# A change to a kernel

A Trainium2 kernel in raw Bass. Each change is traced through the code before it is run; then its result is given, and at the end why.

## The inputs

From the reference program:

~~~python
kernel_name = 'mk_flamingo_gated_d1_seqx_r4_b667d5'
~~~

The reference program's inputs, by name, type and shape:

~~~text
x: float32 [4, 512, 256]
ctx_1024: float32 [4, 1601, 256]
itok_BxS_0_511: int32 [4, 512]
g_xattn: float32 [1]
g_ffn: float32 [1]
L0_xattn_Wq: float32 [256, 256]
L0_xattn_Wkv: float32 [512, 256]
L0_xattn_Wo: float32 [256, 256]
L0_ffn_gate_w: float32 [8, 256]
L0_ffn_w1: float32 [8, 256, 1024]
L0_ffn_b1: float32 [8, 1024]
L0_ffn_w2: float32 [8, 1024, 256]
L0_ffn_b2: float32 [8, 256]
~~~

## The kernel

This version passes the check below. Parts that the changes do not touch are left out, as marked.

~~~python
from contextlib import ExitStack, nullcontext
import concourse.bass as bass
from concourse import mybir
P = 128
F32 = mybir.dt.float32
F16 = mybir.dt.float16
BF16 = mybir.dt.bfloat16
I32 = mybir.dt.int32
U8 = mybir.dt.uint8
U32 = mybir.dt.uint32
ALU = mybir.AluOpType
ACT = mybir.ActivationFunctionType
AX_X = mybir.AxisListType.X
HEADS, WIN, TOP_K = 16, 4, 2
EPS = 1e-5
MASKED = -3.0e38
X_SCALE, W_SCALE, H_SCALE = 64.0, 64.0, 4.0
W_UNSCALE = 1.0 / (H_SCALE * W_SCALE) / W_SCALE
def flamingo_layer(nc, x, ctx_in, seg, g_xattn, g_ffn, Wq, Wkv, Wo, gate_w, w1, b1, w2, b2, out):
    B, S, D = x.shape
    CTX = ctx_in.shape[1]
    E, _, F = w1.shape
    T = B * S // P
    TPB = S // P
    HD = D // HEADS
    KC = D // P
    FC = F // P
    NT = T * TOP_K + E - 1
    FULL = T * TOP_K
    N_TOK = B * S
    CHUNKS = CTX // P
    CTX_ROWS = CTX + WIN - 1
    SLOTS, HOME = 8, 4
    LATE = T - 4
    UNITS = 4 * E
    UC = KC * F // 2
    assert TPB == 4 and KC == 2 and FC == 8 and T == 16 and UNITS == 2 * T and D == 256
    XD = D + E
    b2_split = nc.dram_tensor("b2_split", (2, E, D), F16).ap()
    xd = nc.dram_tensor("tokens_split", (N_TOK, XD), F32).ap()
    kv_near = [nc.dram_tensor(f"near_rows_{b}", (P, 2 * D), F32).ap() for b in range(B)]
    kv_all = nc.dram_tensor("all_rows", (B * CTX_ROWS, 2 * D), F32).ap()
# ... lines 43 to 51 left out
    with ExitStack() as ctx:
        def sb(name, shape, dt):
            return ctx.enter_context(nc.sbuf_tensor(name, shape, dt))
        def sem(name):
            return ctx.enter_context(nc.semaphore(name))
# ... lines 57 to 59 left out
        WT = sb("WT", [P, 2, KC, D], F32)
# ... lines 61 to 75 left out
        ones16 = sb("ones16", [P, P], F16)
# ... lines 77 to 79 left out
        twice = sb("twice", [P, P, 2], F16)
# ... lines 81 to 112 left out
        prob = sb("prob", [P, 2, WIN, HEADS], F32)
# ... lines 114 to 135 left out
        def over(i, *dims, spare=spare):
            names = " ".join("abc"[:len(dims)])
            n = 1
            for d in dims:
                n *= d
            return spare[:, i:i + n].rearrange(f"p ({names}) -> p {names}", **dict(zip("abc", dims)))
# ... lines 142 to 195 left out
        xT = [sel0_16[:, 2176 + 512 * i:2688 + 512 * i].rearrange("p (a c) -> p a c", a=4) for i in range(2)]
# ... lines 197 to 202 left out
        ps = ctx.enter_context(nc.psum_tensor("ps", [P, 8, 512], F32))
# ... lines 204 to 222 left out
        ps_x16 = ps[:, 0, :].bitcast(F16)
# ... lines 224 to 238 left out
        def wait(eng, name, value):
            if not isinstance(value, int) or value > 0:
                eng.wait_ge(s[name], value)
        def slot(u):
            c = u % SLOTS
            if c < HOME:
                return sel[:, c, :, :]
            spot = 16 + 2 * (c - HOME)
            return w_parts[:, spot:spot + 2, :, :].rearrange("p u a c -> p (u a c)").bitcast(F32)\
                .rearrange("p (j c) -> p j c", j=WIN)
        def tiles_in(t, *lags):
            return [0 <= t + lag < T for lag in lags]
        def expert_steps(step, lead, lag):
            for q in range(-lead, NT + lag):
                step(q, q % 4, lambda d: 0 <= q + d < NT)
        def turned_at(u):
            return ps_x2T[:, 0:256] if u < LATE else ps_late[0][:, 0:256]
        def logits_at(u):
            return ps_logit[:, 0:E] if u < LATE else ps_late[1][:, 0:E]
        def norm_call(u):
            return u // 2 if u < LATE else u - LATE // 2
        def tile_count(eng):
            return eng.value_load(tiles_i[0:1, 0:1], min_val=FULL, max_val=NT)
        def filled(eng, tiles, q):
            return eng.If(tiles > q) if q >= FULL else nullcontext()
        def at(v):
            return slice(v, v + 1) if isinstance(v, int) else bass.ds(v, 1)
        def spread_mid(ap, n):
            return ap.rearrange("p (o c) -> p o c", o=1).to_broadcast([P, n, ap.shape[1]])
        def place(v):
            return w_parts[:, at(v), :, :].rearrange("p u a c -> p (u a c)").bitcast(F32)
        def part(v, a):
            return w_parts[:, at(v), a, :].rearrange("p u c -> p (u c)")
        def unit_places(eng, places, u):
            rank, j = u // 4, u % 4
            if j == 0:
                places[:] = [eng.value_load(order_i[0:1, r:r + 1], min_val=1, max_val=E) if r else 0
                             for r in (rank, rank + 1)]
            before_, own = places
            return own * 4 + (j - 2), before_ * 4 + j if j < 2 else own * 4 + (j - 4)
        def flag(eng):
            eng.wait_ge(s["seg_flag"], 1)
            return eng.value_load(general_i[0:1, 0:1], min_val=0, max_val=1)
        def weights_in(eng, t):
            e, k = t // 2, t % 2
            rows = (w1_rows, w2_rows)[k]
            n = (D, F)[k]
            dst = w_parts[:, 2 * t + 2:2 * t + 4, :, :].rearrange("p u a c -> p (u a c)").bitcast(F32)\
                .rearrange("p (k n) -> p k n", k=n // P)
            eng.dma_start(dst, rows[e * n:e * n + n, :].rearrange("(k p) n -> p k n", p=P)).then_inc(s[f"w_in{k}"], 16)
# ... lines 289 to 295 left out
            def tokens_in(b):
                sp.dma_start(xs[:, TPB * b:TPB * b + TPB, :], x_v[:, TPB * b:TPB * b + TPB, :]).then_inc(s[f"x_in{b}"], 16)
            tokens_in(1)
            def chunk(n, done, src, dst):
                sp.dma_start(ctx_g, ctx_rows[bass.ds(src, P), :]).then_inc(s["g_ctx"], 16)
                sp.wait_ge(s["g_kv"], n + 1)
                sp.dma_start(kv_all[bass.ds(dst, P), :], kv_g).then_inc(s["g_stored"], 16)
                wait(sp, "g_stored", done * 16 + 16)
                sp.sem_inc(s["unused"], 1)
# ... lines 305 to 325 left out
            def step(t):
                now, added = tiles_in(t, 0, -2)
                if now and t % 2 == 0 and t < 14:
                    sp.wait_ge(s["kprod"], t + 1)
                    weights_in(sp, t // 2)
                if t == 1:
                    sp.wait_ge(s["b2_hi_ok"], 1)
                    sp.wait_ge(s["b2_lo_ok"], 2)
                    sp.dma_start(b2_split[0], b2_hi[:, :]).then_inc(s["b2_split_out"], 16)
                    sp.dma_start(b2_split[1], b2_lo[:, :]).then_inc(s["b2_split_out"], 16)
                if t == T + 1:
                    sp.wait_ge(s["aT_ps"], T)
                    weights_in(sp, 10)
                if added:
                    sp.wait_ge(s["x1_ok"], t - 1)
                    sp.dma_start(out_v[t - 2], xs[:, t - 2, :]).then_inc(s["out_in"], 16)
                if t == 13:
                    for b in range(B):
                        sp.wait_ge(s[f"kv_out{b}"], 16)
                    sp.wait_ge(s["wT_ok"], 2)
                    sp.wait_ge(s["sel_in7"], 32)
                    for u in range(11, T):
                        weights_in(sp, u)
                if 14 <= t <= T:
                    sp.wait_ge(s["aT_ps"], t - 1)
                    weights_in(sp, t - 7)
# ... lines 352 to 365 left out
        def _(pool):
            pool.memset(ident[:, :], 0.0).then_inc(s["consts"], 1)
            pool.memset(not_ahead[:, :], 0.0).then_inc(s["consts"], 1)
            pool.memset(ones16[:, :], 1.0).then_inc(s["consts"], 1)
            pool.memset(half[:, :], -0.5).then_inc(s["consts"], 1)
            pool.memset(sixteen[:, :], 16.0).then_inc(s["consts"], 1)
# ... lines 372 to 384 left out
            pool.affine_select(out=far_ahead[:, :], in_=far_ahead[:, :], compare_op=ALU.not_equal, fill=4096.0, base=0,
                               pattern=[[-1, P]], channel_multiplier=1).then_inc(s["consts"], 1)
            def first_norms(n, some):
                pool.wait_ge(s["aggr1"], some.stop)
                pool.tensor_scalar(rstd1[:, some], mv1[:, some, 1], EPS, None, ALU.add).then_inc(s["var1"], 1)
                pool.wait_ge(s["var1"], 2 * n - 1)
                pool.tensor_tensor(rstd1[:, some], rstd1[:, some], half[:, some], ALU.pow).then_inc(s["rstd1_ok"], 1)
                pool.wait_ge(s["rstd1_ok"], n)
                pool.tensor_tensor(shift1[:, some], mv1[:, some, 0], rstd1[:, some], ALU.mult).then_inc(s["var1"], 1)
                pool.wait_ge(s["var1"], 2 * n)
                pool.tensor_scalar(shift1[:, some], shift1[:, some], -1.0, None, ALU.mult).then_inc(s["shift1_ok"], 1)
            first_norms(1, slice(0, TPB))
            pool.wait_ge(s["win_ok"], 1)
            general = flag(pool)
            with pool.If(general > 0):
                pool.wait_ge(s["g_stored"], 16 * B * (CHUNKS + WIN))
            def values(u):
                pool.wait_ge(s["prob_ok"], u + 1)
                heads = HEADS if u < T - 1 else HEADS // 2
                v = slot(u)[:, :, D:D + heads * HD].rearrange("p j (h d) -> p j h d", d=HD)
                pr = prob[:, u % 2, :, 0:heads].rearrange("p j (h o) -> p j h o", o=1)\
                    .to_broadcast([P, WIN, heads, HD])
                pool.tensor_tensor(v, v, pr, ALU.mult).then_inc(s["v_ok"], 1)
            def norms(u, n):
                some, i = slice(u % 4, u % 4 + n), norm_call(u)
                pool.wait_ge(s["aggr2"], u + n)
                wait(pool, "x2_ok", u + n - 4)
                pool.tensor_scalar(var2[:, 0:n], mv2[:, some, 1], EPS, X_SCALE ** -2, ALU.add, ALU.mult)\
                    .then_inc(s["var2_ok"], 1)
                pool.wait_ge(s["var2_ok"], i + 1)
                pool.tensor_tensor(rstd2[:, some], var2[:, 0:n], half[:, 0:n], ALU.pow).then_inc(s["rstd2_ok"], 1)
                pool.wait_ge(s["rstd2_ok"], i + 1)
                for c in range(some.start, some.stop):
                    last = pool.tensor_scalar(shift2[:, c:c + 1], mv2[:, c:c + 1, 0], rstd2[:, c:c + 1], -1.0, ALU.mult,
                                              ALU.mult)
                last.then_inc(s["shift2_ok"], 1)
            def gather(u):
                if u % TPB == 0:
                    pool.wait_ge(s[f"kv_out{u // TPB}"], 16)
                wait(pool, "aT_ps", u - SLOTS + 1)
                window = slot(u).rearrange("p j c -> p (j c)")
                with pool.If(general < 1):
                    pool.indirect_dma_start(window, None, kv_near[u // TPB],
                                            bass.IndirectOffsetOnAxis(win_near[:, u:u + 1], 0))\
                        .then_inc(s[f"sel_in{u % SLOTS}"], 16)
                with pool.Else():
                    pool.indirect_dma_start(window, None, kv_all,
                                            bass.IndirectOffsetOnAxis(win_all[:, u:u + 1], 0))\
                        .then_inc(s[f"sel_in{u % SLOTS}"], 16)
            def remainder(u):
                n, m = u % 2, u % 3
                pool.wait_ge(s["x2hi_ok"], u + 1)
                pool.tensor_tensor(xsplit[:, m, D:2 * D], x2[:, n, :], xsplit[:, m, 0:D], ALU.subtract)\
                    .then_inc(s["xsplit_ok"], 1)
            for u in range(2):
                gather(u)
            first_norms(2, slice(TPB, T))
            for u in range(2, 4):
                gather(u)
            pool.wait_ge(s["b2_hi_ok"], 1)
            pool.tensor_scalar(b2_raw[:, :], b2_raw[:, :], 16.0, None, ALU.mult).then_inc(s["b2_lo_ok"], 1)
            pool.wait_ge(s["b2_lo_ok"], 1)
            pool.tensor_tensor(b2_lo[:, :], b2_raw[:, :], b2_hi[:, :], ALU.subtract).then_inc(s["b2_lo_ok"], 1)
            for t in range(T - 1):
                if t >= 1:
                    values(t - 1)
                if t >= 4 and t % 2 == 0:
                    norms(t - 4, 2)
                if t + 4 < T:
                    gather(t + 4)
                if t >= 4:
                    remainder(t - 4)
            values(T - 2)
            norms(T - 4, 1)
            remainder(T - 5)
            values(T - 1)
            norms(T - 3, 1)
            remainder(T - 4)
            norms(T - 2, 1)
            remainder(T - 3)
            norms(T - 1, 1)
            remainder(T - 2)
# ... lines 467 to 473 left out
            tiles = []
            def moe(q, k, live):
                if live(1):
                    if q == -1:
                        pool.wait_ge(s["rt"], RT_LIST)
                        tiles.append(tile_count(pool))
                    with filled(pool, tiles[0] if tiles else None, q + 1):
                        e = pool.value_load(tile_e[0:1, at(q + 1)], min_val=0, max_val=E - 1)
                        pool.wait_ge(s["xT_ps"], q + 2)
                        pool.tensor_tensor(slot_w[:, at(q + 1)], xg[(k + 1) % 4][:, bass.ds(e + D, 1)], valid[:, at(q + 1)],
                                           ALU.mult).then_inc(s["slot_w_ok"], 1)
                if live(4):
                    with filled(pool, tiles[0] if tiles else None, q + 4):
                        wait(pool, "slot_w_ok", q + 1)
                        pool.indirect_dma_start(xg[k], None, xd, bass.IndirectOffsetOnAxis(slot_row[:, at(q + 4)], 0))\
                            .then_inc(s[f"gathered{k}"], 16)
                if live(-1):
                    if q == 1:
                        pool.wait_ge(s["out_in"], 16 * T)
                    with filled(pool, tiles[0] if tiles else None, q - 1):
                        wait(pool, "scattered", q * 16 - 16)
                        pool.wait_ge(s["y_ok"], q)
                        pool.indirect_dma_start(out_rows, bass.IndirectOffsetOnAxis(slot_row[:, at(q - 1)], 0),
                                                y_sb[(k + 3) % 4], None, compute_op=ALU.add).then_inc(s["scattered"], 16)
# ... lines 498 to 501 left out
        def _(act):
# ... lines 503 to 517 left out
            def chunk(n):
                act.wait_ge(s["g_ctxT_ps"], n + 1)
                act.activation(ctxT_g.rearrange("p k c -> p (k c)"), ps[:, 6, 0:256], ACT.Copy).then_inc(s["g_ctxT"], 1)
                act.wait_ge(s["g_kv_ps"], n + 1)
                act.activation(kv_g, ps[:, 5, :], ACT.Copy).then_inc(s["g_kv"], 1)
# ... lines 523 to 527 left out
            def first_x(u):
                act.wait_ge(s["shift1_ok"], 1 if u < TPB else 2)
                wait(act, "xnT_ps", u - 1)
                act.activation(xn[:, u % 2, :], xs[:, u, :], ACT.Identity, scale=rstd1[:, u:u + 1],
                               bias=shift1[:, u:u + 1]).then_inc(s["xn_ok"], 1)
            def first_turned(u):
                act.wait_ge(s["xnT_ps"], u + 1)
                wait(act, "q_ps", u)
                act.activation(xnT[:, :, :].rearrange("p k c -> p (k c)"), ps_t[:, 0:256], ACT.Copy)\
                    .then_inc(s["xnT_ok"], 1)
            def exponentials(t):
                act.wait_ge(s["shifted"], t + 1)
                act.activation(weight[t % 2].rearrange("p j h -> p (j h)"),
                               score[t % 2].rearrange("p j h -> p (j h)"), ACT.Exp,
                               scale=float(HD) ** -0.5).then_inc(s["exped"], 1)
            def attended(u):
                act.wait_ge(s["aT_ps"], u + 1)
                wait(act, "o_ps", u)
                act.activation(aT[:, :, :].rearrange("p k c -> p (k c)"), ps_a[:, 0:256], ACT.Copy)\
                    .then_inc(s["aT_ok"], 1)
            def second_x(u):
                n, c = u % 2, u % 4
                act.wait_ge(s["shift2_ok"], norm_call(u) + 1)
                wait(act, "x2T_ps", u - 1)
                wait(act, "xsplit_ok", u - 1)
                act.activation(x2[:, n, :], xs[:, u, :], ACT.Identity, scale=rstd2[:, c:c + 1],
                               bias=shift2[:, c:c + 1]).then_inc(s["x2_ok"], 1)
            def first_half(u):
                act.wait_ge(s["x2_ok"], u + 1)
                wait(act, f"xd_out{u % 3}", 16 * (u // 3))
                act.activation(xsplit[:, u % 3, 0:D], x2[:, u % 2, :], ACT.Copy).then_inc(s["x2hi_ok"], 1)
            def token_out(u):
                act.wait_ge(s["xsplit_ok"], u + 1)
                act.dma_start(xd_v[u][:, 0:D], xsplit[:, u % 3, :].bitcast(F32)).then_inc(s[f"xd_out{u % 3}"], 16)
            def second_turned(u):
                act.wait_ge(s["x2T_ps"], u + 1)
                wait(act, "logit_ps", u)
                act.activation(x2T[:, :, :].rearrange("p k c -> p (k c)"), turned_at(u), ACT.Copy).then_inc(s["x2T_ok"], 1)
            def logits_kept(u):
                act.wait_ge(s["logit_ps"], u + 1)
                act.activation(logit[:, u, :], logits_at(u), ACT.Copy, scale=1.0 / X_SCALE).then_inc(s["logit_ok"], 1)
# ... lines 569 to 600 left out
                if t + 2 < T:
                    first_turned(t + 2)
                if t >= 5:
                    logits_kept(t - 5)
                if t >= 4:
                    second_turned(t - 4)
            token_out(T - 6)
            logits_kept(T - 6)
            second_x(T - 5)
            first_half(T - 5)
            exponentials(T - 1)
            attended(T - 2)
            second_turned(T - 5)
            second_x(T - 4)
            first_half(T - 4)
            token_out(T - 5)
            attended(T - 1)
            logits_kept(T - 5)
            second_turned(T - 4)
# ... lines 620 to 624 left out
            logits_kept(T - 4)
            second_x(T - 2)
            second_turned(T - 3)
            token_out(T - 3)
            logits_kept(T - 3)
            second_turned(T - 2)
            logits_kept(T - 2)
            second_x(T - 1)
            second_turned(T - 1)
            logits_kept(T - 1)
            for u in (T - 2, T - 1):
                first_half(u)
            act.wait_ge(s["rt"], RT_SHIFT_LATE)
            act.activation(r_ex[:, LATE:T, :], r_tmp[:, LATE:T, :], ACT.Exp).then_inc(s["rt_exp"], 1)
# ... lines 639 to 659 left out
            def split_weights(u):
                raw, to = unit_places(act, places, u)
                wait(act, "w_lo_ok", u - 1)
                act.activation(part(to, 0), place(raw), ACT.Copy, scale=W_SCALE).then_inc(s["w_hi_ok"], 1)
            act.wait_ge(s["rt"], RT_ORDER)
            for k in range(2):
                act.wait_ge(s[f"w_in{k}"], 16 * E)
            for u in range(2):
                split_weights(u)
            def moe(q, k, live):
                if live(0):
                    n = k % 2
                    with filled(act, tiles, q):
                        e = act.value_load(tile_e[0:1, at(q)], min_val=0, max_val=E - 1)
                        biases = b1T[:, bass.ds(e * FC, FC)]
                        for c in range(FC):
                            if c % 4 == 0:
                                act.wait_ge(s["h_ps"], q * 2 + (c // 4 + 1))
                                wait(act, "hlo_ok", q * 2 - 4 + (c // 4 + 1))
                            act.activation(h32[n][:, c * P:c * P + P], ps_h[n][:, c * P:c * P + P], ACT.Silu,
                                           bias=biases[:, c:c + 1], scale=1.0 / (X_SCALE * W_SCALE))\
                                .then_inc(s["silu_ok"], 1)
                if q < UNITS - 4:
                    split_weights(q + 4)
                if q == 0:
                    act.wait_ge(s["from_ps"], 1)
                    act.activation(e_from[:, :], ps_from[0:E, 0:1], ACT.Copy).then_inc(s["from_ok"], 1)
                    act.wait_ge(s["from_ok"], 1)
                    act.activation(e_prev[:, :], ones16[0:E, :], ACT.Copy, scale=e_from[:, 0:1]).then_inc(s["prev_ok"], 1)
# ... lines 689 to 692 left out
        def _(pe):
# ... lines 694 to 698 left out
            def context_turn(b, bank, first):
                for c in range(KC):
                    mm = pe.transpose(ps[:, bank, first + c * P:first + c * P + P], ctx0[:, b, c * P:c * P + P], ident[:, :])
                return mm
# ... lines 703 to 741 left out
            def query(u):
                if u == 0:
                    pe.wait_ge(s["wT_ok"], 1)
                pe.wait_ge(s["xnT_ok"], u + 1)
                wait(pe, "kprod", u - 1)
                for c in range(KC):
                    mm = pe.matmul(ps_q[u % 2][:, 0:D], xnT[:, c, :], WqT[:, c, :], start=(c == 0), stop=(c == KC - 1))
                mm.then_inc(s["q_ps"], 1)
            def first_turn(u):
                pe.wait_ge(s["xn_ok"], u + 1)
                wait(pe, "xnT_ok", u)
                for c in range(KC):
                    mm = pe.transpose(ps_t[:, c * P:c * P + P], xn[:, u % 2, c * P:c * P + P], ident[:, :])
                mm.then_inc(s["xnT_ps"], 1)
            def values(u):
                wait(pe, "aT_ok", u)
                if u == T - 1:
                    pe.wait_ge(s["v_ok_dve"], 1)
                for c in range(KC) if u < T - 1 else (1, 0):
                    if u < T - 1 or c == 0:
                        pe.wait_ge(s["v_ok"], u + 1)
                    for j in range(WIN):
                        mm = pe.matmul(ps_a[:, c * P:c * P + P], slot(u)[:, j, D + c * P:D + c * P + P],
                                       ident[:, :], start=(j == 0), stop=(j == WIN - 1))
                mm.then_inc(s["aT_ps"], 1)
            def outputs(u):
                pe.wait_ge(s["aT_ok"], u + 1)
                wait(pe, "x1_ok", u)
                for c in range(KC):
                    mm = pe.matmul(ps_o[:, 0:D], aT[:, c, :], WoT[:, c, :], start=(c == 0), stop=(c == KC - 1))
                mm.then_inc(s["o_ps"], 1)
            def second_turn(u):
                pe.wait_ge(s["x2_ok"], u + 1)
                if u < LATE:
                    wait(pe, "logit_ok", u)
                elif u == LATE:
                    pe.wait_ge(s["xnT_ok"], T)
                else:
                    pe.wait_ge(s["x2T_ok"], u)
                for c in range(KC):
                    mm = pe.transpose(turned_at(u)[:, c * P:c * P + P], x2[:, u % 2, c * P:c * P + P], ident[:, :])
                mm.then_inc(s["x2T_ps"], 1)
            def logits(u):
                pe.wait_ge(s["x2T_ok"], u + 1)
                if u == LATE:
                    pe.wait_ge(s["kprod"], T - 1)
                elif u > LATE:
                    pe.wait_ge(s["logit_ok"], u)
                for c in range(KC):
                    mm = pe.matmul(logits_at(u), x2T[:, c, :], gateT[:, c, :], start=(c == 0), stop=(c == KC - 1))
                mm.then_inc(s["logit_ps"], 1)
# ... lines 793 to 816 left out
                    first_turn(t + 2)
                if t >= 5:
                    logits(t - 5)
                outputs(t - 1)
                if t >= 4:
                    second_turn(t - 4)
            logits(T - 6)
            values(T - 2)
            second_turn(T - 5)
            outputs(T - 2)
            values(T - 1)
            second_turn(T - 4)
            logits(T - 5)
            outputs(T - 1)
            logits(T - 4)
            second_turn(T - 3)
            logits(T - 3)
            second_turn(T - 2)
            logits(T - 2)
            second_turn(T - 1)
            logits(T - 1)
            pe.wait_ge(s["rt"], RT_CUM)
            last = r_cum[:, :, T - 1:T].rearrange("p e o -> p (e o)")
            pe.matmul(ps_members, ones16[:, :], last, start=True, stop=True).then_inc(s["rt_ps"], 1)
            pe.matmul(ps_row, ones16[:, :], last, start=True, stop=False)
            pe.matmul(ps_row, far_ahead[:, :], r_m16[:, 0, :], start=False, stop=False)
            pe.matmul(ps_row, ident16[:, :], row16[:, :], start=False, stop=True).then_inc(s["row_ps"], 1)
            pe.matmul(ps_base, not_ahead[:, :], r_m16[:, :, :], start=True, stop=False)
            pe.matmul(ps_base, ones16[:, :], r_cum[:, :, :].rearrange("p e t -> p t e"), start=False, stop=True)\
                .then_inc(s["rt_ps"], 1)
            def spin(n):
                for _ in range(n):
                    pe.matmul(ps[:, 5, 0:2 * P], ones16[:, :], twice[:, :, :], start=True, stop=True)
            spin(16)
            pe.wait_ge(s["rt"], RT_FIRST)
            pe.matmul(ps_span[0:E, 0:1], r_first[0:1, :], ident[0:1, 0:1], start=True, stop=True)
            pe.matmul(ps_span[0:E, 1:2], r_first[0:1, :], ident[0:1, 0:1], start=True, stop=False)
            pe.matmul(ps_span[0:E, 1:2], r_tf[0:1, :], ident[0:1, 0:1], start=False, stop=True).then_inc(s["span_ps"], 1)
            def rows_into_list(first, last):
                for n in range(first, last):
                    mm = pe.matmul(ps_list[:, 1:NT + 1], row_hot[:, n // 2, :, n % 2], col_tok[:, n // 2, :, n % 2],
                                   start=(n == 0), stop=(n == 2 * T - 1))
                return mm
# ... lines 860 to 873 left out
            pe.wait_ge(s["pad_ok"], 1)
            pe.matmul(ps_tile[:, 0:NT], e_pad[:, :], e_new[:, :], start=True, stop=True).then_inc(s["tile_ps"], 1)
            pe.wait_ge(s["rt"], RT_ROWS + 2)
            rows_into_list(16, 24)
            spin(1)
            pe.wait_ge(s["rt"], RT_ROWS + 3)
            rows_into_list(24, 2 * T).then_inc(s["list_ps"], 1)
            spin(24)
            pe.wait_ge(s["rt"], RT_LIST)
            tiles = tile_count(pe)
            before_of = [pe.alloc_register(f"before_{n}") for n in range(8)]
            expert_of = [pe.alloc_register(f"expert_{n}") for n in range(8)]
            w_bytes = w_parts[:, :, :, :].rearrange("p u a c -> p (u a c)").bitcast(U8)
            def block_byte(register, top):
                return pe.snap(pe.snap(register, min_val=0, max_val=top) * (4 * 2 * UC * 2))
            def weights_at(first, unit, part, column, n):
                return w_bytes[:, bass.ds(first + (((unit * 2 + part) * UC + column) * 2), n * 2)].bitcast(F16)
            def up_chunk(q, n, c, first):
                products = []
                for kc in range(KC):
                    hi = weights_at(first, kc, 0, c * P, P)
                    lo = weights_at(first, kc, 1, c * P, P)
                    products += [(hi, xT[n][:, kc, :]), (hi, xT[n][:, KC + kc, :]), (lo, xT[n][:, kc, :])]
                for i, (w, xx) in enumerate(products):
                    mm = pe.matmul(ps_h[n][:, c * P:c * P + P], w, xx, start=(i == 0), stop=(i == len(products) - 1))
                if c % 4 == 3:
                    mm.then_inc(s["h_ps"], 1)
            def down_chunk(q, n, c, first, e):
                both = weights_at(first, KC + c // 4, 0, c % 4 * D, 2 * UC).rearrange("p (a c) -> p a c", a=2)[:, :, 0:D]
                rhi = weights_at(first, KC + c // 4, 0, c % 4 * D, D)
                hi, lo = h_hi[n][:, c * P:c * P + P], h_lo[n][:, c * P:c * P + P]
                sides = ps_y[n].rearrange("p (a c) -> p a c", a=2)
                if c < FC - 1:
                    pe.matmul(sides, hi, both, start=(c == 0), stop=False)
                    if c == 0:
                        pe.matmul(ps_y[n][:, 0:D], sixteen[:, :], b2_of(e), start=False, stop=False)
                    mm = pe.matmul(ps_y[n][:, 0:D], lo, rhi, start=False, stop=False)
                    if c == FC // 2 - 1:
                        mm.then_inc(s["y_half"], 1)
                else:
                    pe.matmul(ps_y[n][:, 0:D], lo, rhi, start=False, stop=False)
                    pe.matmul(sides, hi, both, start=False, stop=True).then_inc(s["y_ps"], 1)
            def turn(q):
                pe.wait_ge(s[f"gathered{q % 4}"], 16 * (q // 4 + 1))
                for h in range(4):
                    mm = pe.transpose(ps_x16[:, h * P:h * P + P], xg16[q % 4][:, h * P:h * P + P], ident16[:, :])
                mm.then_inc(s["xT_ps"], 1)
            b2_bytes = b2_rows[:, :].bitcast(U8)
            def b2_of(register):
                return b2_bytes[:, bass.ds(pe.snap(pe.snap(register, min_val=0, max_val=E - 1) * (D * 2)), D * 2)]\
                    .bitcast(F16)
            def registers_for(t):
                n, some = t % 8, slice(t, min(t + 4, NT))
                count = some.stop - some.start
                pe.reg_load(before_of[n:n + count], tile_p[0:1, some])
                pe.reg_load(expert_of[n:n + count], tile_e[0:1, some])
            def moe(q, k, live):
                n = (k + 1) % 2
                if q == -2:
                    registers_for(0)
                if q == 0:
                    pe.wait_ge(s["rt"], RT_PREV)
                    pe.matmul(ps_from[0:E, 0:1], r_prev[0:1, :], ident[0:1, 0:1], start=True, stop=True)\
                        .then_inc(s["from_ps"], 1)
                if q == 2:
                    pe.wait_ge(s["prev_ok"], 1)
                    pe.matmul(ps_prev[:, 0:NT], e_prev[:, :], e_own[:, :], start=True, stop=True)\
                        .then_inc(s["prev_ps"], 1)
                if q == 1:
                    pe.wait_ge(s["b2_rows_in"], 16)
                if k == 3 and q < FULL - 4:
                    pe.wait_ge(s["w_lo_ok"], q + 3)
                if k == 1 and 0 < q < FULL:
                    pe.wait_ge(s["w_lo_ok"], q + 3)
                up, down = before_of[(q + 1) % 8], expert_of[(q - 1) % 8]
                if q + 1 >= FULL:
                    with filled(pe, tiles, q - 1):
                        first = block_byte(down, E - 1)
                        pe.wait_ge(s["hlo_ok"], q * 2)
                        for c in range(FC):
                            down_chunk(q - 1, n, c, first, down)
                    if live(2):
                        with filled(pe, tiles, q + 2):
                            turn(q + 2)
                    if live(1):
                        with filled(pe, tiles, q + 1):
                            first = block_byte(up, E)
                            pe.wait_ge(s["xT_ok"], q + 2)
                            for c in range(FC):
                                up_chunk(q + 1, n, c, first)
                else:
                    if live(1):
                        up_first = block_byte(up, E)
                        pe.wait_ge(s["xT_ok"], q + 2)
                    if live(-1):
                        down_first = block_byte(down, E - 1)
                    for c in range(FC):
                        if c % 4 == 0:
                            wait(pe, "hlo_ok", q * 2 - 1 + c // 4)
                        if live(1):
                            up_chunk(q + 1, n, c, up_first)
                        if live(-1):
                            down_chunk(q - 1, n, c, down_first, down)
                        if live(2) and c == TURN_AT:
                            with filled(pe, tiles, q + 2):
                                turn(q + 2)
                if k == 2 and live(2):
                    if q == 2:
                        pe.wait_ge(s["rt"], RT_PLACES)
                    registers_for(q + 2)
            expert_steps(moe, 2, 1)
        @block.vector
        def _(dve):
            v = nc.vector
            dve.wait_ge(s["consts"], 11)
            v.tensor_copy(ident16[:, :], ident[:, :]).then_inc(s["cast_consts"], 1)
            v.tensor_copy(iota[:, :], iota_i[:, :]).then_inc(s["cast_consts"], 1)
# ... lines 991 to 1007 left out
            dve.wait_ge(s["seg_f"], 1)
            v.tensor_reduce(seg_top[:, :], segr[:, :], AX_X, ALU.max).then_inc(s["seg_top_ok"], 1)
            dve.wait_ge(s["segt_ps"], 1)
            v.tensor_scalar(segt[:, :], ps[:, 7, 0:T], 0.0, None, ALU.max).then_inc(s["segt_ok"], 1)
            dve.wait_ge(s["segt_ok"], 1)
            for j in range(WIN):
                v.tensor_scalar(mask[:, :, j], segt[:, :], float(j), MASKED, ALU.is_lt, ALU.mult)
            v.tensor_scalar(win_f[:, :], segt[:, :], float(1 - WIN), 0.0, ALU.add, ALU.max).then_inc(s["segt_ok"], 1)
            dve.wait_ge(s["segt_ok"], 2)
            v.tensor_scalar(win_near[:, :], win_f[:, :], float(P - WIN), None, ALU.min)
# ... lines 1018 to 1044 left out
            def step(t):
                now, added = tiles_in(t, 0, -2)
                c, n = t % SLOTS, t % 2
                if now:
                    keys = slot(t)[:, :, 0:D]
                    dve.wait_ge(s["q_ps"], t + 1)
                    dve.wait_ge(s[f"sel_in{c}"], 16 * (t // SLOTS + 1))
                    v.tensor_tensor(keys, keys, spread_mid(ps_q[n][:, 0:D], WIN), ALU.mult).then_inc(s["kprod"], 1)
                    dve.wait_ge(s["kprod"], t + 1)
                    if t == 0:
                        dve.wait_ge(s["kv_ok0"], 2)
                    v.tensor_reduce(score[n], keys.rearrange("p j (h d) -> p j h d", d=HD), AX_X, ALU.add)\
                        .then_inc(s["scored"], 1)
                    dve.wait_ge(s["scored"], t + 1)
                    m = mask[:, t, :].rearrange("p (j o) -> p j o", o=1).to_broadcast([P, WIN, HEADS])
                    v.tensor_tensor(score[n], score[n], m, ALU.add).then_inc(s["masked"], 1)
                    dve.wait_ge(s["masked"], t + 1)
                    v.tensor_reduce(top[:, :], score[n].rearrange("p j h -> p h j"), AX_X, ALU.max)\
                        .then_inc(s["topped"], 1)
                    dve.wait_ge(s["topped"], t + 1)
                    v.tensor_tensor(score[n], score[n], spread_mid(top[:, :], WIN), ALU.subtract)\
                        .then_inc(s["shifted"], 1)
                if added:
                    residual(t - 2)
                if now:
                    dve.wait_ge(s["exped"], t + 1)
                    wait(dve, "v_ok", t - 1)
                    v.tensor_reduce(den[:, :], weight[n].rearrange("p j h -> p h j"), AX_X, ALU.add)\
                        .then_inc(s["summed"], 1)
                    dve.wait_ge(s["summed"], t + 1)
                    v.reciprocal(rden[:, :], den[:, :]).then_inc(s["inverted"], 1)
                    dve.wait_ge(s["inverted"], t + 1)
                    v.tensor_tensor(prob[:, n, :, :], weight[n], spread_mid(rden[:, :], WIN), ALU.mult)\
                        .then_inc(s["prob_ok"], 1)
                if added:
                    second_moments(t - 2)
            def residual(u):
                if u == 0:
                    dve.wait_ge(s["gates_t"], 1)
                dve.wait_ge(s["o_ps"], u + 1)
                row = xs[:, u, :]
                v.scalar_tensor_tensor(out=row, in0=ps_o[:, 0:D], scalar=tanh_g[:, 0:1], in1=row,
                                       op0=ALU.mult, op1=ALU.add).then_inc(s["x1_ok"], 1)
                dve.wait_ge(s["x1_ok"], u + 1)
                v.bn_stats(st2[:, :], row).then_inc(s["stats2"], 1)
            def second_moments(u):
                dve.wait_ge(s["stats2"], u + 1)
                wait(dve, "shift2_ok", norm_call(u - 4) + 1 if u >= 4 else 0)
                v.bn_aggr(mv2[:, u % 4, :], st2[:, :]).then_inc(s["aggr2"], 1)
            for t in range(T):
                step(t)
            dve.wait_ge(s["prob_ok"], T)
            rest = slot(T - 1)[:, :, D + D // 2:2 * D].rearrange("p j (h d) -> p j h d", d=HD)
            pr = prob[:, (T - 1) % 2, :, HEADS // 2:HEADS].rearrange("p j (h o) -> p j h o", o=1)\
                .to_broadcast([P, WIN, HEADS // 2, HD])
            v.tensor_tensor(rest, rest, pr, ALU.mult).then_inc(s["v_ok_dve"], 1)
            residual(T - 2)
            second_moments(T - 2)
            v.tensor_scalar(gate2[:, :], tanh_g[:, 1:2], W_UNSCALE * W_SCALE, None, ALU.mult)
            done = [0]
            def link(ins):
                done[0] += 1
                ins.then_inc(s["rt"], 1)
                dve.wait_ge(s["rt"], done[0])
            def by_expert(ap):
                return ap.rearrange("p (t o) -> p t o", o=1).to_broadcast([P, ap.shape[1], E])
            experts = iota[:, 0:E]
            def shifted_logits(some):
                dve.wait_ge(s["logit_ok"], some.stop)
                link(v.tensor_reduce(r_mx[:, some], logit[:, some, :], AX_X, ALU.max))
                link(v.tensor_tensor(r_tmp[:, some, :], logit[:, some, :], by_expert(r_mx[:, some]), ALU.subtract))
            def choose(some, part):
                n = some.stop - some.start
                dve.wait_ge(s["rt_exp"], part + 1)
# ... lines 1119 to 1177 left out
            def count(ins):
                done[0] += 1
                ins.then_inc(s["rt"], 1)
            def spread_pairs(ap, n):
                return ap.rearrange("p (n o i) -> p n o i", o=1, i=2).to_broadcast([P, ap.shape[1] // 2, n, 2])
            def over_pairs(n, width):
                return twice[:, 0:width, :].rearrange("p (o r) i -> p o r i", o=1).to_broadcast([P, n, width, 2])
# ... lines 1185 to 1226 left out
            def experts_above():
                link(v.tensor_scalar(r_key[:, :], r_rank[:, :], -1.0, None, ALU.add))
                above = r_key[:, :].rearrange("p (e o) -> p e o", o=1).to_broadcast([P, E, E])
                link(v.tensor_tensor(r_by[:, :, :], spread_mid(r_rank[:, :], E), above, ALU.is_equal))
                link(v.tensor_tensor(r_by[:, :, :], r_by[:, :, :], spread_mid(iota[:, 1:E + 1], E), ALU.mult))
                link(v.tensor_reduce(r_prev[:, :], r_by[:, :, :], AX_X, ALU.add))
                assert done[0] == RT_PREV
            places = []
            def split_weights(u):
                raw, to = unit_places(dve, places, u)
                dve.wait_ge(s["w_hi_ok"], u + 1)
                v.scalar_tensor_tensor(out=part(to, 1), in0=place(raw), scalar=W_SCALE, in1=part(to, 0),
                                       op0=ALU.mult, op1=ALU.subtract).then_inc(s["w_lo_ok"], 1)
# ... lines 1240 to 1242 left out
            def halves(q, n, h):
                cols = slice(512 * h, 512 * h + 512)
                dve.wait_ge(s["silu_ok"], q * FC + 4 * (h + 1))
                wait(dve, "y_ps" if h else "y_half", q - 1)
                v.tensor_scalar(h_hi[n][:, cols], h32[n][:, cols], H_SCALE, None, ALU.mult).then_inc(s["hhi_ok"], 1)
                dve.wait_ge(s["hhi_ok"], q * 2 + (h + 1))
                v.scalar_tensor_tensor(out=h_lo[n][:, cols], in0=h32[n][:, cols], scalar=H_SCALE,
                                       in1=h_hi[n][:, cols], op0=ALU.mult, op1=ALU.subtract).then_inc(s["hlo_ok"], 1)
            def moe(q, k, live):
                n, m = k % 2, (k + 1) % 2
                if live(2):
                    with filled(dve, tiles, q + 2):
                        dve.wait_ge(s["xT_ps"], q + 3)
                        wait(dve, "h_ps", q * 2 + 2)
                        v.tensor_copy(xT[n].rearrange("p a c -> p (a c)"), ps_x16[:, 0:512]).then_inc(s["xT_ok"], 1)
                if q == -2:
                    experts_above()
                if q == 2:
                    dve.wait_ge(s["prev_ps"], 1)
                    link(v.tensor_copy(tile_p[:, 4:NT], ps_prev[:, 4:NT]))
                    assert done[0] == RT_PLACES
                if live(0):
                    with filled(dve, tiles, q):
                        halves(q, n, 1)
                if q < UNITS - 4:
                    split_weights(q + 4)
                if q + 1 >= FULL and live(-1):
                    rows_out(q, k, m)
                if live(1):
                    with filled(dve, tiles, q + 1):
                        halves(q + 1, m, 0)
                if q + 1 < FULL and live(-1):
                    rows_out(q, k, m)
            def rows_out(q, k, m):
                with filled(dve, tiles, q - 1):
                    dve.wait_ge(s["y_ps"], q)
                    dve.wait_ge(s["slot_w_ok"], q)
                    wait(dve, "scattered", q * 16 - 64)
                    v.tensor_scalar(y_low[m], ps_y[m][:, D:2 * D], slot_w[:, at(q - 1)], None, ALU.mult)\
                        .then_inc(s["y_low_ok"], 1)
                    wait(dve, "y_low_ok", q)
                    v.scalar_tensor_tensor(out=y_sb[(k + 3) % 4], in0=ps_y[m][:, 0:D], scalar=slot_w[:, at(q - 1)],
                                           in1=y_low[m], op0=ALU.mult, op1=ALU.add).then_inc(s["y_ok"], 1)
            expert_steps(moe, 2, 1)
RT_SHIFT, RT_SHIFT_LATE, RT_CUM, RT_COMB, RT_FIRST, RT_HOT, RT_ROWS, RT_ORDER = 2, 12, 21, 22, 29, 34, 39, 45
RT_SLOT, RT_LIST, RT_PREV, RT_PLACES = 49, 52, 56, 57
TURN_AT = 2
TABLES = 3
_INS = ["x", "ctx_1024", "itok_BxS_0_511", "g_xattn", "g_ffn", "L0_xattn_Wq", "L0_xattn_Wkv", "L0_xattn_Wo",
        "L0_ffn_gate_w", "L0_ffn_w1", "L0_ffn_b1", "L0_ffn_w2", "L0_ffn_b2"]
def kernel(**inputs):
# ... lines 1294 to 1299 left out
    for name in _INS:
        a = _np.ascontiguousarray(inputs[name])
        arrays[f"in_{name}"] = a
        args.append(nc.dram_tensor(f"in_{name}", a.shape, _mybir.dt.from_np(a.dtype), kind="ExternalInput").ap())
    shape = inputs["x"].shape
    args.append(nc.dram_tensor("out_0", shape, _mybir.dt.float32, kind="ExternalOutput").ap())
# ... lines 1306 to 1309 left out
~~~

## The check

Each version is built for the chip and then run in the instruction-level simulator with its race detector on. The run must end, and the outputs must be finite and agree with the reference within bounds. A version can fail by a data race, a semaphore race, a deadlock, NaN or inf, wrong values, a read of memory that it has not written, or a refusal by the build. The simulator fills memory that was never written with NaN and refuses most reads of bytes that still belong to an earlier tile.

## Change 1, to the kernel above

~~~diff
--- before.py
+++ after.py
@@ -400,10 +400,8 @@
                 pool.wait_ge(s["g_stored"], 16 * B * (CHUNKS + WIN))
             def values(u):
                 pool.wait_ge(s["prob_ok"], u + 1)
-                heads = HEADS if u < T - 1 else HEADS // 2
-                v = slot(u)[:, :, D:D + heads * HD].rearrange("p j (h d) -> p j h d", d=HD)
-                pr = prob[:, u % 2, :, 0:heads].rearrange("p j (h o) -> p j h o", o=1)\
-                    .to_broadcast([P, WIN, heads, HD])
+                v = slot(u)[:, :, D:2 * D].rearrange("p j (h d) -> p j h d", d=HD)
+                pr = prob[:, u % 2, :, :].rearrange("p j (h o) -> p j h o", o=1).to_broadcast([P, WIN, HEADS, HD])
                 pool.tensor_tensor(v, v, pr, ALU.mult).then_inc(s["v_ok"], 1)
             def norms(u, n):
                 some, i = slice(u % 4, u % 4 + n), norm_call(u)
@@ -436,11 +434,9 @@
                 pool.wait_ge(s["x2hi_ok"], u + 1)
                 pool.tensor_tensor(xsplit[:, m, D:2 * D], x2[:, n, :], xsplit[:, m, 0:D], ALU.subtract)\
                     .then_inc(s["xsplit_ok"], 1)
-            for u in range(2):
+            for u in range(HOME):
                 gather(u)
             first_norms(2, slice(TPB, T))
-            for u in range(2, 4):
-                gather(u)
             pool.wait_ge(s["b2_hi_ok"], 1)
             pool.tensor_scalar(b2_raw[:, :], b2_raw[:, :], 16.0, None, ALU.mult).then_inc(s["b2_lo_ok"], 1)
             pool.wait_ge(s["b2_lo_ok"], 1)
@@ -452,12 +448,12 @@
                     norms(t - 4, 2)
                 if t + 4 < T:
                     gather(t + 4)
-                if t >= 4:
+                if 4 <= t < T - 2:
                     remainder(t - 4)
             values(T - 2)
+            remainder(T - 6)
             norms(T - 4, 1)
             remainder(T - 5)
-            values(T - 1)
             norms(T - 3, 1)
             remainder(T - 4)
             norms(T - 2, 1)
@@ -604,12 +600,12 @@
                     logits_kept(t - 5)
                 if t >= 4:
                     second_turned(t - 4)
-            token_out(T - 6)
             logits_kept(T - 6)
+            exponentials(T - 1)
             second_x(T - 5)
             first_half(T - 5)
-            exponentials(T - 1)
             attended(T - 2)
+            token_out(T - 6)
             second_turned(T - 5)
             second_x(T - 4)
             first_half(T - 4)
@@ -628,8 +624,8 @@
             token_out(T - 3)
             logits_kept(T - 3)
             second_turned(T - 2)
+            second_x(T - 1)
             logits_kept(T - 2)
-            second_x(T - 1)
             second_turned(T - 1)
             logits_kept(T - 1)
             for u in (T - 2, T - 1):
@@ -755,11 +751,11 @@
                 mm.then_inc(s["xnT_ps"], 1)
             def values(u):
                 wait(pe, "aT_ok", u)
-                if u == T - 1:
-                    pe.wait_ge(s["v_ok_dve"], 1)
-                for c in range(KC) if u < T - 1 else (1, 0):
-                    if u < T - 1 or c == 0:
+                for c in range(KC):
+                    if u < T - 1:
                         pe.wait_ge(s["v_ok"], u + 1)
+                    else:
+                        pe.wait_ge(s["v_ok_dve"], c + 1)
                     for j in range(WIN):
                         mm = pe.matmul(ps_a[:, c * P:c * P + P], slot(u)[:, j, D + c * P:D + c * P + P],
                                        ident[:, :], start=(j == 0), stop=(j == WIN - 1))
@@ -820,6 +816,9 @@
                 outputs(t - 1)
                 if t >= 4:
                     second_turn(t - 4)
+            def spin(n):
+                for _ in range(n):
+                    pe.matmul(ps[:, 5, 0:2 * P], ones16[:, :], twice[:, :, :], start=True, stop=True)
             logits(T - 6)
             values(T - 2)
             second_turn(T - 5)
@@ -830,11 +829,16 @@
             outputs(T - 1)
             logits(T - 4)
             second_turn(T - 3)
+            spin(2)
             logits(T - 3)
             second_turn(T - 2)
+            spin(2)
             logits(T - 2)
+            spin(4)
             second_turn(T - 1)
+            spin(2)
             logits(T - 1)
+            spin(24)
             pe.wait_ge(s["rt"], RT_CUM)
             last = r_cum[:, :, T - 1:T].rearrange("p e o -> p (e o)")
             pe.matmul(ps_members, ones16[:, :], last, start=True, stop=True).then_inc(s["rt_ps"], 1)
@@ -844,10 +848,7 @@
             pe.matmul(ps_base, not_ahead[:, :], r_m16[:, :, :], start=True, stop=False)
             pe.matmul(ps_base, ones16[:, :], r_cum[:, :, :].rearrange("p e t -> p t e"), start=False, stop=True)\
                 .then_inc(s["rt_ps"], 1)
-            def spin(n):
-                for _ in range(n):
-                    pe.matmul(ps[:, 5, 0:2 * P], ones16[:, :], twice[:, :, :], start=True, stop=True)
-            spin(16)
+            spin(24)
             pe.wait_ge(s["rt"], RT_FIRST)
             pe.matmul(ps_span[0:E, 0:1], r_first[0:1, :], ident[0:1, 0:1], start=True, stop=True)
             pe.matmul(ps_span[0:E, 1:2], r_first[0:1, :], ident[0:1, 0:1], start=True, stop=False)
@@ -878,11 +879,11 @@
             spin(1)
             pe.wait_ge(s["rt"], RT_ROWS + 3)
             rows_into_list(24, 2 * T).then_inc(s["list_ps"], 1)
-            spin(24)
+            spin(36)
             pe.wait_ge(s["rt"], RT_LIST)
             tiles = tile_count(pe)
-            before_of = [pe.alloc_register(f"before_{n}") for n in range(8)]
-            expert_of = [pe.alloc_register(f"expert_{n}") for n in range(8)]
+            before_of = [pe.alloc_register(f"before_{n}") for n in range(8 + NT - FULL - 4)]
+            expert_of = [pe.alloc_register(f"expert_{n}") for n in range(8 + NT - FULL - 4)]
             w_bytes = w_parts[:, :, :, :].rearrange("p u a c -> p (u a c)").bitcast(U8)
             def block_byte(register, top):
                 return pe.snap(pe.snap(register, min_val=0, max_val=top) * (4 * 2 * UC * 2))
@@ -922,8 +923,10 @@
             def b2_of(register):
                 return b2_bytes[:, bass.ds(pe.snap(pe.snap(register, min_val=0, max_val=E - 1) * (D * 2)), D * 2)]\
                     .bitcast(F16)
+            def register(t):
+                return t % 8 if t < FULL + 4 else 8 + t - FULL - 4
             def registers_for(t):
-                n, some = t % 8, slice(t, min(t + 4, NT))
+                n, some = register(t), slice(t, min(t + 4, NT))
                 count = some.stop - some.start
                 pe.reg_load(before_of[n:n + count], tile_p[0:1, some])
                 pe.reg_load(expert_of[n:n + count], tile_e[0:1, some])
@@ -945,7 +948,7 @@
                     pe.wait_ge(s["w_lo_ok"], q + 3)
                 if k == 1 and 0 < q < FULL:
                     pe.wait_ge(s["w_lo_ok"], q + 3)
-                up, down = before_of[(q + 1) % 8], expert_of[(q - 1) % 8]
+                up, down = before_of[register(min(q + 1, NT - 1))], expert_of[register(max(q - 1, 0))]
                 if q + 1 >= FULL:
                     with filled(pe, tiles, q - 1):
                         first = block_byte(down, E - 1)
@@ -954,6 +957,7 @@
                             down_chunk(q - 1, n, c, first, down)
                     if live(2):
                         with filled(pe, tiles, q + 2):
+                            pe.wait_ge(s["xT_ok"], q + 2)
                             turn(q + 2)
                     if live(1):
                         with filled(pe, tiles, q + 1):
@@ -962,6 +966,8 @@
                             for c in range(FC):
                                 up_chunk(q + 1, n, c, first)
                 else:
+                    if q == -1:
+                        spin(5)
                     if live(1):
                         up_first = block_byte(up, E)
                         pe.wait_ge(s["xT_ok"], q + 2)
@@ -977,10 +983,12 @@
                         if live(2) and c == TURN_AT:
                             with filled(pe, tiles, q + 2):
                                 turn(q + 2)
-                if k == 2 and live(2):
+                if k == 2 and q + 2 < FULL + 4:
                     if q == 2:
                         pe.wait_ge(s["rt"], RT_PLACES)
                     registers_for(q + 2)
+                if q == FULL - 4:
+                    registers_for(FULL + 4)
             expert_steps(moe, 2, 1)
         @block.vector
         def _(dve):
@@ -1094,10 +1102,11 @@
             for t in range(T):
                 step(t)
             dve.wait_ge(s["prob_ok"], T)
-            rest = slot(T - 1)[:, :, D + D // 2:2 * D].rearrange("p j (h d) -> p j h d", d=HD)
-            pr = prob[:, (T - 1) % 2, :, HEADS // 2:HEADS].rearrange("p j (h o) -> p j h o", o=1)\
-                .to_broadcast([P, WIN, HEADS // 2, HD])
-            v.tensor_tensor(rest, rest, pr, ALU.mult).then_inc(s["v_ok_dve"], 1)
+            for c in range(KC):
+                part_v = slot(T - 1)[:, :, D + c * P:D + c * P + P].rearrange("p j (h d) -> p j h d", d=HD)
+                pr = prob[:, (T - 1) % 2, :, c * HEADS // 2:c * HEADS // 2 + HEADS // 2]\
+                    .rearrange("p j (h o) -> p j h o", o=1).to_broadcast([P, WIN, HEADS // 2, HD])
+                v.tensor_tensor(part_v, part_v, pr, ALU.mult).then_inc(s["v_ok_dve"], 1)
             residual(T - 2)
             second_moments(T - 2)
             v.tensor_scalar(gate2[:, :], tanh_g[:, 1:2], W_UNSCALE * W_SCALE, None, ALU.mult)
@@ -1250,11 +1259,8 @@
                                        in1=h_hi[n][:, cols], op0=ALU.mult, op1=ALU.subtract).then_inc(s["hlo_ok"], 1)
             def moe(q, k, live):
                 n, m = k % 2, (k + 1) % 2
-                if live(2):
-                    with filled(dve, tiles, q + 2):
-                        dve.wait_ge(s["xT_ps"], q + 3)
-                        wait(dve, "h_ps", q * 2 + 2)
-                        v.tensor_copy(xT[n].rearrange("p a c -> p (a c)"), ps_x16[:, 0:512]).then_inc(s["xT_ok"], 1)
+                if live(2) and q + 1 < FULL:
+                    tokens_in_place(q, n)
                 if q == -2:
                     experts_above()
                 if q == 2:
@@ -1266,13 +1272,21 @@
                         halves(q, n, 1)
                 if q < UNITS - 4:
                     split_weights(q + 4)
-                if q + 1 >= FULL and live(-1):
-                    rows_out(q, k, m)
+                if q + 1 >= FULL:
+                    if live(-1):
+                        rows_out(q, k, m)
+                    if live(2):
+                        tokens_in_place(q, n)
                 if live(1):
                     with filled(dve, tiles, q + 1):
                         halves(q + 1, m, 0)
                 if q + 1 < FULL and live(-1):
                     rows_out(q, k, m)
+            def tokens_in_place(q, n):
+                with filled(dve, tiles, q + 2):
+                    dve.wait_ge(s["xT_ps"], q + 3)
+                    wait(dve, "h_ps", q * 2 + 2)
+                    v.tensor_copy(xT[n].rearrange("p a c -> p (a c)"), ps_x16[:, 0:512]).then_inc(s["xT_ok"], 1)
             def rows_out(q, k, m):
                 with filled(dve, tiles, q - 1):
                     dve.wait_ge(s["y_ps"], q)
~~~

### Trace

1. The hunks, in order.
   - Pool `values`: always all heads, on `slot(u)` columns D..2D and `prob[:, u%2]`, incrementing `v_ok`.
   - Pool start: gathers 0..3 all precede `first_norms(2)`.
   - Pool tail: `remainder(10)` moves behind `values(T-2)`, and `values(T-1)` goes.
   - Act tail: `exponentials(T-1)` is earlier, `token_out(T-6)` is later, and `second_x(T-1)` precedes `logits_kept(T-2)`.
   - PE `values(T-1)`: waits on `v_ok_dve` 1, then 2.
   - PE `spin`: defined earlier, with new calls on PSUM bank 5, reading `ones16` and `twice`.
   - PE registers: 8 becomes 8+NT-FULL-4 in each list, with a new index function `register`.
   - PE turn: a new wait on `xT_ok`, and `spin(5)` at q=-1.
   - DVE: both value halves for T-1.
   - DVE `tokens_in_place`: moves after `rows_out` once q+1 >= FULL.

2. Does any wait miss the sixteenth `v_ok`? Pool now makes 15 increments (u=0..14). PE waits for `u + 1` only for u<15, so at most 15. DVE waits for `t - 1`, at most 14. No printed wait needs 16.

3. Is the last V product complete and ordered? T-1=15 is slot 7. DVE waited for `sel_in7` 32 in step 15 and for `prob_ok` 16. With c=0 it writes columns 256..383 using heads 0..7, and with c=1 columns 384..511 using heads 8..15. PE reads the same 128 columns after `v_ok_dve` c+1. While DVE computes c=1, PE reads only c=0's columns. Weight load 10 overwrites slot 7 only after `aT_ps` 16, which follows both products.

4. Is every remainder issued once, and in order? The loop runs t=0..14. The condition `4 <= t < 14` gives remainders 0..9, then come 10, 11, 12, 13 and 14. The last sits in left-out lines, as before. Norms are pairs up to (10,11), then 12, 13, 14 and 15, unchanged. Gathers 0..3 all use batch 0, already awaited by `kv_out0`, so issuing 2 and 3 before `aggr1` adds no dependency.

5. Can the Act tail deadlock? `exponentials(15)` waits for `shifted` 16. DVE step 15 needs step 14 finished: `exped` 15, `v_ok` 13 and `o_ps` 13, all from earlier loop work, and its own `q_ps` 16 and `sel_in7` 32. `shifted` comes before `residual(13)`, and the later `attended(14)` is not needed. `token_out(10)` waits for `xsplit_ok` 11. Pool gives that after `values(14)`, which needs `prob_ok` 15, and that needs `exped` 15. `second_x(11)` needs `xsplit_ok` 10 (remainder 9, at t=13) and `shift2_ok` 6 (norms(10,2), at t=14). `second_x(12)` needs `xsplit_ok` 11 and `shift2_ok` 7, and Pool delivers both without a later Act action.

6. Are the xsplit buffers still reused in order? `first_half(11)` uses buffer 2 and needs `xd_out2` 48 (tokens 2, 5, 8). `first_half(12)` needs `xd_out0` 64, through token 9. `first_half(13)` needs `xd_out1` 64, whose last member is token 10, and `token_out(10)` is still ahead of it on Act. The move holds.

7. Does `second_x(15)` ahead of `logits_kept(14)` block? It needs `x2T_ps` 14, `xsplit_ok` 14 and `shift2_ok` 10. `second_turn(13)` and `remainder(13)` are earlier work. Norms 15 needs `aggr2` 16 from DVE. Printed DVE waits on logits go by `some.stop`; the choose lines between are partly left out. PE `logits(14)` depends on `second_turned(14)`, which precedes `second_x(15)`. No cycle is visible.

8. Are the early spins safe? The first `spin(2)` now stands behind `second_turn(13)`, before any `rt` wait. It writes bank 5, columns 0..255, and reads `twice`. The map of banks (lines 204 to 222) and the writer of `twice` are left out. If bank 5 held `ps_o`, residual(15) could still be reading; if it held `ps_late[1]`, late logits could be. If it held `ps_a`, `outputs(15)` already waited for `aT_ok` 16, so it would be free. The old `ps_x2T` and `ps_logit` are free too: `logits(12)` waited for `x2T_ok` 13, and on Act `second_turned(12)` follows `logits_kept(11)`. The printed lines do not name the bank's owner, so this stays an open risk. `ones16` comes from an early memset.

9. Is `spin(5)` at q=-1 safe? `spin(36)` already wrote bank 5 after `list_ps`, and PE has since waited for `RT_LIST`. Between them PE wrote only bank 0, through `turn`. The following `up_chunk(0)` starts its groups with `start=True`. Both streams are TensorE, and the Trainium skill's page on TensorE states that matmuls complete in program order. Nothing is lost here.

10. Do the registers hold the right tile? UNITS = 4E = 32 gives E=8, FULL=32, NT=39, and 11 registers in each list. `register(35)`=3, `register(36)`=8, `register(38)`=10. `registers_for` runs at q=-2 (tile 0), 2 (4..7), ..., 30 (32..35 into 0..3). At q=30, `up` is register 7 (tile 31) and `down` is register 5 (tile 29), so neither is overwritten. At q=28 `registers_for(36)` loads three values into 8..10, long after `RT_PLACES` at q=2. At q=39, `down` is tile 38 in register 10, and `up` is clamped and not live. Six more registers are allocated; the Trainium skill does not give a limit.

11. Does the moved token copy race or cycle? At q=30 DVE copies tile 32 the old way. At q=31 it does `halves(31,1)`, `rows_out` for tile 30, then the copy of tile 33. PE at q=31 finishes tile 30 (hlo_ok 62), waits for `xT_ok` 33 (tile 32), turns tile 33, and runs up(32). DVE's `rows_out` needs `y_ps` 31, already issued ahead of that turn. The copy of 33 needs `xT_ps` 34 and `h_ps` 64, the latter protecting `xT[1]`. At q=32 PE needs `hlo_ok` 64, from DVE q=31's `halves(31,1)`, then `xT_ok` 34, which DVE gives before `halves(32,0)`. The last live turn, q=36, waits for `xT_ok` 38, from q=35. Inside `tiles > q + 2` the lower tile is filled too. The new wait closes the bank 0 overwrite and makes no cycle.

12. Does Pool still keep up? `slot_w` for q+1 needs `xT_ps` q+2, from PE trip q-1. That trip waits on the DVE copy of trip q-2, whose `rows_out` needs `slot_w_ok` q-2, from Pool trip q-4. It advances backwards in time, so it ends.

13. Weighing: every ordering that can be counted closes. The riskiest new access is the early write of bank 5 with its read of `twice`, whose owners are unseen. Among the accesses that do close, the riskiest is the reordered turn, closed by `pe.wait_ge(s["xT_ok"], q + 2)`. The forecast is a pass, with a data race at bank 5 as the main alternative.

Verdict before the run: it passes the check (chance of passing: 76 in 100).

### Result

The version passed the check. It also gave the right result on a Trainium2 chip.

## Why change 1 passed

A near version failed with a data race:

~~~text
PsumBankConflict: PSUM bank conflict (core 0): PE WRITE(ps) and the earlier DVE READ(ps) both use PSUM bank 0, partitions 0-31, and nothing orders them: the earlier instruction is DVE instruction #590 and engine PE is only synchronized with DVE instructions through #587.
Prior Instruction I-15185 : DVE TensorCopy wait:S[h_ps]>=64 out=[dt.float16@sel_set+2688:[[16384, 128], [1, 512]]] in=[dt.float16@ps_set:[[8192, 128], [1, 512]]]  update:S[xT_ok]++1
[cut]
~~~

From that version to this one:

~~~diff
--- before.py
+++ after.py
@@ -958,4 +958,5 @@
                     if live(2):
                         with filled(pe, tiles, q + 2):
+                            pe.wait_ge(s["xT_ok"], q + 2)
                             turn(q + 2)
                     if live(1):
@@ -1259,5 +1260,5 @@
             def moe(q, k, live):
                 n, m = k % 2, (k + 1) % 2
-                if q + 1 < FULL:
+                if live(2) and q + 1 < FULL:
                     tokens_in_place(q, n)
                 if q == -2:
~~~

The place most exposed is PSUM bank 0, through `ps_x16`. PE `turn(q+2)` overwrites it, and DVE's `tokens_in_place` reads it.

Before the change, DVE copied tile 33 at the head of trip 31, ahead of `halves(31,1)`. PE's wait at trip 32, `pe.wait_ge(s["hlo_ok"], q * 2)`, value 64, therefore also covered that copy. The change moves the copy behind `halves(31,1)` and `rows_out`, so `hlo_ok` 64 no longer says anything about it. The added `pe.wait_ge(s["xT_ok"], q + 2)`, value 34, restores the order before `turn(34)`.

The near version lacks that line. Its message names DVE instruction #590 as the earlier read of bank 0. The TensorCopy printed waits on `h_ps` >= 64, which gives q = 31, and writes at offset 2688, which is `xT[1]`: the copy of tile 33. The PE write is not named; it is likely `turn(34)`. The message says that PE was synchronized only through #587. The later `xT_ok` wait in front of `up_chunk` came after the turn.

The rule comes from the message and from the Trainium skill's PSUM page: two engines on one bank and quadrant must be ordered. This version also ran correctly on the chip; the near version on a chip was not run.

The trace in hindsight. Step 11 decided it: the moved copy, `xT_ok` 34 at q=32 and 38 at q=36 recount correctly, though it does not spell out that `hlo_ok` 64 had covered the copy before. Steps 7 and 8 rested partly on left-out lines. The pass settles for the checker the early bank 5 writes, the read of `twice`, the six extra registers and the unseen `choose` ordering; the chip run gave the right result as well. Step 13 ranked bank 5 first, while the near version's failure lay in bank 0.

To carry over. When a PSUM read is moved later on its engine, recheck which semaphore value the next writer of that bank waits for: a wait on earlier work of the same engine may have covered the read only through its old position.
